# A change to a kernel

A Trainium2 kernel in raw Bass. Each change is traced through the code before it is run; then its result is given, and at the end why.

## The inputs

From the reference program:

~~~python
kernel_name = 'mk_gnn_preln_d2_gnn_r32_c69fe7'
~~~

The reference program's inputs, by name, type and shape:

~~~text
x: float32 [3125, 64]
src: int32 [103125]
dst: int32 [103125]
edge_weight: float32 [103125]
L0_gnn_W: float32 [64, 128]
L0_gnn_bn_gamma: float32 [64]
L0_gnn_bn_beta: float32 [64]
L0_gnn_bn_mean: float32 [64]
L0_gnn_bn_var: float32 [64]
L1_gnn_manifold_weights: float32 [11]
~~~

## The kernel

This version passes the check below. Parts that the changes do not touch are left out, as marked.

~~~python
from contextlib import ExitStack
import concourse.bass as bass
from concourse import mybir
F32 = mybir.dt.float32
F16 = mybir.dt.float16
I32 = mybir.dt.int32
I16 = mybir.dt.int16
ALU = mybir.AluOpType
ACT = mybir.ActivationFunctionType
AX = mybir.AxisListType
N = 3125
C = 64
P = 125
NJ = N // P
E = 103125
T = E // P
G = 11
SLOTS = 3
NG = T // G
BODY = NG // SLOTS
OH = 3
BUNDLES = [tuple(range(k, min(k + 2, G))) for k in range(0, G, 2)]
NB = len(BUNDLES)
PIECES = [(0, 6), (6, G)]
WINDOW = P
TROWS = T // G
Q_UP = 256.0
CHUNK = 500
BPC = CHUNK // P
CHUNKS = [(c * CHUNK, min(CHUNK, N - c * CHUNK)) for c in range(-(-N // CHUNK))]
NC = len(CHUNKS)
LAYERS = 10
UJ = 5
NQ = NJ // UJ
RESIDENT = (1, 4)
STREAMED = (NC - 1) * (NQ - len(RESIDENT))
RING = 3
LN_EPS = 1e-5
BN_EPS = 1e-5
NORM_EPS = 1e-8
W_UP = 512.0
RSQRT_MAGIC = float(0x5F3759DF)
A_HI = 2.0 ** -11
H_UP = 4096.0
UNSCALE = 1.0 / (W_UP * A_HI * H_UP)
def gnn_kernel(nc, x_d, src_d, dst_d, ew_d, w_d, gamma_d, beta_d, mean_d, var_d, mix_d, out_d):
    p_d = nc.dram_tensor("p_rows", (N, C), F32, kind="Internal").ap()
    q_d = nc.dram_tensor("q_rows", (N + 1, C), F32, kind="Internal").ap()
    q16_d = nc.dram_tensor("q_halves", (N, 2 * C), F16, kind="Internal").ap()
    key_d = nc.dram_tensor("key_rows", (T, P), F32, kind="Internal").ap()
    adj_d = nc.dram_tensor("adjacency", (N * N + 2 * P, 1), F32, kind="Internal").ap()
    adj_rows = adj_d[0:N * N, :].rearrange("(j p d) o -> p j (d o)", p=P, d=N)
    split_d = nc.dram_tensor("split_units", (STREAMED, P, UJ * 2 * CHUNK), F16, kind="Internal").ap()
    ctx = ExitStack()
    with ctx:
        def sb(name, shape, dt):
            return ctx.enter_context(nc.sbuf_tensor(name, shape, dt))
        def sem(name):
            return ctx.enter_context(nc.semaphore(name))
        ps = [ctx.enter_context(nc.psum_tensor(f"bank{b}", [128, 512], F32)) for b in range(8)]
# ... lines 61 to 66 left out
        UNIT = UJ * 2 * CHUNK
        LAST = NJ * 2 * P
        n_res = (NC - 1) * len(RESIDENT)
        ARENA = (n_res + RING) * UNIT + LAST
# ... lines 71 to 77 left out
        def carve(shape, dt):
            n = 1
            for s in shape:
                n *= s
            halves = n if dt in (F16, I16) else 2 * n
            at[0] += at[0] % 2
            v = arena[:, at[0]:at[0] + halves]
            at[0] += halves
            assert at[0] <= ARENA
            v = v if dt == F16 else v.bitcast(dt)
            if len(shape) == 2:
                v = v.rearrange("p (a b) -> p a b", b=shape[1])
            return v
        src_f = carve([T], F32)
        dst_f = carve([T], F32)
        w_up = carve([T], F32)
        key_f = carve([T], F32)
        to_spare = carve([T], F32)
        in_window = carve([T], F32)
        cols = carve([T], F32)
        q_index = carve([T], I32)
        w16 = carve([T, 2], F16)
        window_node = carve([NG], F32)
        first_node = carve([NG], F32)
        first_i = carve([NG], I32)
        outside = carve([NG], I32)
        iota16 = carve([N + 1], I16)
        onehot = [carve([N + 1], F16) for _ in range(OH)]
        ident = carve([P], F32)
        ones = carve([P], F32)
        before = carve([2, P], F16)
        iota_sq = carve([P], I32)
        spare_i = carve([1], I32)
        spare_f = carve([1], F32)
        row_f = carve([1], F32)
        rows_at = at[0]
        keyrow = [carve([G, P], F32) for _ in range(SLOTS)]
        dstrow = [carve([G, P], I32) for _ in range(SLOTS)]
        rows = [arena[:, rows_at + k * 2 * G * P:rows_at + (k + 1) * 2 * G * P].bitcast(F32)
                .rearrange("p (a b) -> p a b", b=P) for k in range(6)]
        src_row_i, dst_row_i, w_row, src_row, dst_row, key_row = rows
        src_row_i, dst_row_i = src_row_i.bitcast(I32), dst_row_i.bitcast(I32)
        pick_dst = [carve([G, P], F16) for _ in range(SLOTS)]
        REP = sum((2 * len(b) - 1) * P for b in BUNDLES)
        repeat = [carve([REP], F16) for _ in range(SLOTS)]
        count = carve([G], F32)
        shift = carve([G], F32)
        src_x = [carve([G], I32) for _ in range(SLOTS)]
        q_x = carve([G], I32)
        adj_x = [carve([G], I32) for _ in range(SLOTS)]
        src_c = [carve([G], F32) for _ in range(SLOTS)]
        key_c = carve([G], F32)
# ... lines 130 to 132 left out
        w_sum = [carve([G], F32) for _ in range(SLOTS)]
        q_window = [carve([2 * C], F16) for _ in range(SLOTS)]
        gathers_at = at[0]
        p_g = [carve([G, C], F32) for _ in range(SLOTS)]
# ... lines 137 to 152 left out
        halves_sb = [sb(f"halves_sb{k}", [128, CHUNK], F32) for k in range(2)]
        stat = [sb(f"stat{k}", [P, NJ], F32) for k in range(4)]
        square = sb("square", [P, BPC * C], F32)
        h_new = sb("h_new", [P, BPC * C], F32)
        n_sq = [sb(f"n_sq{k}", [P, BPC], F32) for k in range(2)]
        n_eps = [sb(f"n_eps{k}", [P, BPC], F32) for k in range(2)]
        n_tanh = [sb(f"n_tanh{k}", [P, BPC], F32) for k in range(2)]
        factor = [sb(f"factor{k}", [P, BPC], F32) for k in range(2)]
        iota_fold = halves_sb[1][:, 0:C].bitcast(I32)
        fold_b = halves_sb[0][:, 0:C]
        edges_loaded, x_loaded, bn_loaded, mix_loaded, w_loaded = (
            sem(n) for n in ("edges_loaded", "x_loaded", "bn_loaded", "mix_loaded", "w_loaded"))
        iotas_ready, ident_ready, zeros_ready = sem("iotas_ready"), sem("ident_ready"), sem("zeros_ready")
        zero_filled = sem("zero_filled")
        key_ready, rows_turned, columns_copied, columns_ready, key_stored = (
            sem(n) for n in ("key_ready", "rows_turned", "columns_copied", "columns_ready", "key_stored"))
        firsts_ready, firsts_spread, inside_ready, inside_summed, windows_ready = (
            sem(n) for n in ("firsts_ready", "firsts_spread", "inside_ready", "inside_summed", "windows_ready"))
        window_made, window_out = sem("window_made"), sem("window_out")
        q_ready, q_step, q_landed = sem("q_ready"), sem("q_step"), sem("q_landed")
        h0_ready, h0_turned, h0t_copied = sem("h0_ready"), sem("h0_turned"), sem("h0t_copied")
        w_turned, w_folded, pq_made, pq_ready, pq_stored = (
            sem("w_turned"), sem("w_folded"), sem("pq_made"), sem("pq_ready"), sem("pq_stored"))
        dve_step = sem("dve_step")
        keyrow_loaded = [sem(f"keyrow_loaded{s}") for s in range(SLOTS)]
        gathered = [sem(f"gathered{s}") for s in range(SLOTS)]
        keyrow_free, bundles_begun, groups_begun, repeat_ready, repeat_out, prep_ready = (
            sem("keyrow_free"), sem("bundles_begun"), sem("groups_begun"), sem("repeat_ready"), sem("repeat_out"), sem("prep_ready"))
        scattered = sem("scattered")
        pre_ready, msg_hi_ready, msg_ready = sem("pre_ready"), sem("msg_hi_ready"), sem("msg_ready")
        msg_done = sem("msg_done")
        pq_copied = sem("pq_copied")
        onehot_ready, onehot_free = sem("onehot_ready"), sem("onehot_free")
        out0_ready, out0_copied, out0_turned, out0_added = (
            sem("out0_ready"), sem("out0_copied"), sem("out0_turned"), sem("out0_added"))
        h1_ready = sem("h1_ready")
        adj_loaded = [sem(f"adj_loaded{k}") for k in range(2)]
        adj_hi_ready, adj_split, stage_free = sem("adj_hi_ready"), sem("adj_split"), sem("stage_free")
        unit_stored = sem("unit_stored")
        streamed = [sem(f"streamed{k}") for k in range(RING)]
        unit_used = sem("unit_used")
        product_ready, bank_free, turned, squared, eps_ready, tanh_ready, new_ready, hi_ready, hh_ready = (
            sem(n) for n in ("product_ready", "bank_free", "turned", "squared", "eps_ready", "tanh_ready",
                             "new_ready", "hi_ready", "hh_ready"))
        out_stored = sem("out_stored")
        block = ctx.enter_context(nc.Block())
        units = [(c, q) for c in range(NC - 1) for q in range(NQ)]
# ... lines 200 to 206 left out
        SPLITS = [(c, q, UJ * q, UJ) for c, q in units] + [(NC - 1, 0, 0, 20), (NC - 1, 1, 20, 5)]
        def split_out(c, q):
            if c == NC - 1:
                return last_adj[:, 20 * q:20 + 5 * q]
            return res[resident_of[c, q]] if (c, q) in resident_of else ring[streamed_of[c, q] % 2]
        @block.sync
        def _(sp):
# ... lines 214 to 227 left out
            sp.dma_start(q_d[N:N + 1, :], zeros[0:1, 0:C]).then_inc(pq_stored, 16)
            sp.dma_start(q16_d.rearrange("(j p) c -> p j c", p=P), q16).then_inc(pq_stored, 16)
            sp.wait_ge(pq_stored, 64)
            sp.wait_ge(key_stored, 16)
            sp.wait_ge(columns_ready, 1)
            sp.wait_ge(windows_ready, 1)
            key_flat = key_d.rearrange("t p -> (t p)")
            with sp.Fori(0, BODY) as i:
                for s in range(SLOTS):
                    g = i * SLOTS + s
                    node = sp.value_load(first_i[0:1, bass.ds(g, 1)], min_val=0, max_val=N - WINDOW)
                    sp.wait_ge(keyrow_free, g + 1)
                    sp.dma_start(keyrow[s].rearrange("p a b -> p (a b)"),
                                 key_flat[bass.ds(g * (G * P), G * P)].partition_broadcast(P)
                                 ).then_inc(keyrow_loaded[s], 16)
                    sp.dma_start(dstrow[s].rearrange("p a b -> p (a b)"),
                                 dst_d[bass.ds(g * (G * P), G * P)].partition_broadcast(P)
                                 ).then_inc(keyrow_loaded[s], 16)
                    sp.wait_ge(window_out, g * 2 + 2)
                    sp.dma_start(q_window[s], q16_d[bass.ds(node, WINDOW), :]).then_inc(keyrow_loaded[s], 16)
            sp.wait_ge(scattered, 16 * T + 16)
            sp.wait_ge(hh_ready, NC)
            for k, (c, q, j0, nj) in enumerate(SPLITS):
                d0, nd = CHUNKS[c]
                if k >= 2:
                    sp.wait_ge(stage_free, k - 1)
                sp.dma_start(stage[k % 2][:, 0:nj * nd].rearrange("p (j d) -> p j d", d=nd),
                             adj_rows[:, j0:j0 + nj, d0:d0 + nd]).then_inc(adj_loaded[k % 2], 16)
            sp.wait_ge(unit_stored, 16 * STREAMED)
            sp.wait_ge(stage_free, len(SPLITS))
            with sp.Fori(0, LAYERS // 2) as i:
                for v in range(2 * STREAMED):
                    sp.wait_ge(unit_used, i * (2 * STREAMED) + (v + 1))
                    sp.dma_start(ring[v % RING].rearrange("p j h d -> p (j h d)"),
                                 split_d[v % STREAMED]).then_inc(streamed[v % RING], 16)
            sp.wait_ge(hh_ready, NC * (LAYERS + 1))
            sp.dma_start(out_d.rearrange("(j p) c -> p j c", p=P), z_acc[:]).then_inc(out_stored, 16)
            sp.wait_ge(out_stored, 16)
        @block.gpsimd
        def _(pool):
            nc.gpsimd.iota(iota16, pattern=[[1, N + 1]], base=0, channel_multiplier=0).then_inc(iotas_ready, 1)
            nc.gpsimd.iota(iota_sq, pattern=[[1, P]], base=0, channel_multiplier=-1).then_inc(iotas_ready, 1)
            nc.gpsimd.iota(spare_i, pattern=[[1, 1]], base=N * N, channel_multiplier=1).then_inc(iotas_ready, 1)
            nc.gpsimd.iota(iota_fold, pattern=[[1, C]], base=0, channel_multiplier=-1).then_inc(iotas_ready, 1)
            pool.sem_inc(bundles_begun, 2 * NB)
            pool.wait_ge(zeros_ready, 1)
            nc.gpsimd.dma_start(adj_d[N * N:N * N + 2 * P, :].rearrange("(p a) o -> p (a o)", a=2), zeros[:, 0:2]
                                ).then_inc(scattered, 16)
            pool.wait_ge(pq_stored, 64)
            pool.wait_ge(windows_ready, 1)
            pool.wait_ge(zero_filled, 16 * NJ)
            def group(i, s):
                pool.wait_ge(prep_ready, i * SLOTS + (s + 1))
                pool.sem_inc(groups_begun, 1)
                for bundle in BUNDLES:
                    for k in bundle:
                        nc.gpsimd.indirect_dma_start(
                            out=p_g[s][:, k, :], out_offset=None, in_=p_d,
                            in_offset=bass.IndirectOffsetOnAxis(ap=src_x[s][:, k:k + 1], axis=0)
                        ).then_inc(gathered[s], 16)
                    pool.wait_ge(scattered, i * (SLOTS * G * 16) + (s * G + bundle[0]) * 16 + 16)
                    pool.sem_inc(bundles_begun, 1)
                    for k in bundle:
                        nc.gpsimd.indirect_dma_start(
                            out=adj_d, out_offset=bass.IndirectOffsetOnAxis(ap=adj_x[s][:, k:k + 1], axis=0),
                            in_=w_sum[s][:, k:k + 1], in_offset=None, compute_op=ALU.add).then_inc(scattered, 16)
                g = i * SLOTS + s
                some_outside = pool.value_load(outside[0:1, bass.ds(g, 1)], min_val=0, max_val=G * P)
                with pool.If(some_outside > 0):
                    nc.gpsimd.tensor_copy(q_x, q_index[:, bass.ds(g * G, G)]).then_inc(q_step, 1)
                    pool.wait_ge(q_step, 1)
                    pool.sem_clear(q_step)
                    pool.wait_ge(gathered[s], i * (16 * G) + 16 * G)
                    pool.sem_inc(groups_begun, 1)
                    for k in range(G):
                        nc.gpsimd.indirect_dma_start(
                            out=p_g[s][:, k, :], out_offset=None, in_=q_d,
                            in_offset=bass.IndirectOffsetOnAxis(ap=q_x[:, k:k + 1], axis=0),
                            compute_op=ALU.add).then_inc(q_landed, 16)
                    pool.wait_ge(q_landed, 16 * G)
                    pool.sem_clear(q_landed)
                pool.sem_inc(q_ready, 1)
            with nc.gpsimd.Fori(0, BODY) as i:
                for s in range(SLOTS):
                    group(i, s)
        @block.scalar
        def _(act):
            act.sem_inc(window_out, 2 * SLOTS)
            act.wait_ge(zeros_ready, 1)
            for j in range(NJ):
                nc.scalar.dma_start(adj_rows[:, j, :], zeros).then_inc(zero_filled, 16)
            def window_rows(g, s, piece):
                k0, k1 = PIECES[piece]
                act.wait_ge(window_made, g * 2 + (piece + 1))
                if piece == 0:
                    nc.scalar.activation(later[s], ps[7][0:P, REP_AT:REP_AT + 2 * G], ACT.Copy).then_inc(repeat_out, 1)
                nc.scalar.activation(msg[s][:, k0:k1, :],
                                     ps[7][0:P, 0:(k1 - k0) * C].rearrange("p (k c) -> p k c", c=C),
                                     ACT.Copy, scale=1.0 / Q_UP).then_inc(window_out, 1)
            def message(g, s):
                act.wait_ge(pre_ready, g + 1)
                nc.scalar.activation(msg[s], msg[s], ACT.Silu).then_inc(msg_done, 1)
                act.wait_ge(msg_done, g + 1)
                nc.scalar.activation(msg16[s][:, :, 0:C], msg[s], ACT.Copy).then_inc(msg_hi_ready, 1)
# ... lines 332 to 338 left out
            for s in range(SLOTS):
                g = (BODY - 1) * SLOTS + s
                if g + 1 < NG:
                    window_rows(g + 1, (s + 1) % SLOTS, 0)
                message(g, s)
                if g + 1 < NG:
                    window_rows(g + 1, (s + 1) % SLOTS, 1)
            act.wait_ge(out0_ready, 1)
            for c, (d0, nd) in enumerate(CHUNKS):
                if c >= 2:
                    act.wait_ge(out0_turned, c - 1)
                nc.scalar.activation(halves_sb[c % 2][:, 0:nd], ps[c][:, 0:nd], ACT.Copy).then_inc(out0_copied, 1)
            act.wait_ge(h1_ready, 1)
            nc.scalar.activation(hh[0][0][:, :, 0:C], norm_c, ACT.Copy, scale=H_UP).then_inc(hi_ready, 1)
# ... lines 353 to 368 left out
            act.wait_ge(unit_stored, 16 * STREAMED)
            act.sem_inc(bank_free, NC)
            with nc.scalar.Fori(0, LAYERS // 2) as i:
                for half in range(2):
                    for c, (d0, nd) in enumerate(CHUNKS):
# ... lines 374 to 376 left out
                        act.wait_ge(product_ready, k + 1)
                        nc.scalar.activation(halves_sb[b][:, 0:nd], ps[ACC[c]][:, 0:nd], ACT.Copy,
                                             scale=UNSCALE).then_inc(bank_free, 1)
                        act.wait_ge(turned, k + 1)
                        nc.scalar.activation(square[:, 0:w], ps[TURN[c]][0:P, 0:w], ACT.Square).then_inc(squared, 1)
                        act.wait_ge(eps_ready, k + 1)
                        nc.scalar.activation(n_tanh[b][:, 0:nd // P], n_eps[b][:, 0:nd // P],
# ... lines 384 to 390 left out
        def _(dve):
            done = [0]
            def link(ins):
                done[0] += 1
                ins.then_inc(dve_step, 1)
                dve.wait_ge(dve_step, done[0])
            def rsqrt(did, y, t, v):
                yi = y.bitcast(I32)
                did(nc.vector.tensor_scalar(yi, v.bitcast(I32), 1, None, ALU.logical_shift_right))
                did(nc.vector.tensor_scalar(yi, yi, -1.0, RSQRT_MAGIC, ALU.mult, ALU.add))
                for _ in range(3):
                    did(nc.vector.scalar_tensor_tensor(out=t, in0=y, scalar=-0.5, in1=y, op0=ALU.mult, op1=ALU.mult))
                    did(nc.vector.tensor_tensor(t, t, v, ALU.mult))
                    did(nc.vector.scalar_tensor_tensor(out=y, in0=t, scalar=1.5, in1=y, op0=ALU.add, op1=ALU.mult))
            def layernorm_relu(x, out, sq):
                mean, var, neg, rstd = (s[:, :] for s in stat)
                wide = (lambda v: v.unsqueeze(2).to_broadcast([P, NJ, C]))
                link(nc.vector.tensor_reduce(out=mean, in_=x, axis=AX.X, op=ALU.add))
                link(nc.vector.tensor_scalar(neg, mean, -1.0 / C, None, ALU.mult))
                link(nc.vector.tensor_tensor(out, x, wide(neg), ALU.add))
                link(nc.vector.tensor_tensor(sq, out, out, ALU.mult))
                link(nc.vector.tensor_reduce(out=var, in_=sq, axis=AX.X, op=ALU.add))
                link(nc.vector.tensor_scalar(neg, var, 1.0 / C, LN_EPS, ALU.mult, ALU.add))
                rsqrt(link, rstd, mean, neg)
                link(nc.vector.tensor_tensor(sq, out, wide(rstd), ALU.mult))
                return nc.vector.tensor_scalar(out, sq, 0.0, None, ALU.max)
            dve.sem_inc(keyrow_free, SLOTS)
            nc.vector.memset(zeros, 0.0).then_inc(zeros_ready, 1)
            nc.vector.memset(zeros16, 0.0).then_inc(zeros_ready, 1)
            dve.wait_ge(x_loaded, 16)
            layernorm_relu(z_acc[:], norm_c, norm_s).then_inc(h0_ready, 1)
            dve.wait_ge(iotas_ready, 4)
            link(nc.vector.tensor_scalar(ident, iota_sq, 0.0, None, ALU.is_equal))
            nc.vector.memset(ones, 1.0)
            nc.vector.memset(before[:, 0, :], 1.0)
            nc.vector.tensor_scalar(before[:, 1, :], iota_sq, 0.0, None, ALU.is_lt)
            link(nc.vector.tensor_copy(spare_f, spare_i))
            nc.vector.tensor_scalar(row_f, spare_f, -float(N * N), None, ALU.add)
            nc.vector.tensor_scalar(fold_b, iota_fold, -float(C), None, ALU.is_equal)
            link(nc.vector.tensor_scalar(fold[:], iota_fold, 0.0, None, ALU.is_equal))
            link(nc.vector.tensor_tensor(fold[:], fold[:], fold_b, ALU.add))
            dve.sem_inc(ident_ready, 1)
            dve.wait_ge(edges_loaded, 48)
            nc.vector.tensor_copy(dst_row[0:TROWS], dst_row_i[0:TROWS])
            link(nc.vector.tensor_copy(src_row[0:TROWS], src_row_i[0:TROWS]))
            link(nc.vector.scalar_tensor_tensor(
                out=key_row[0:TROWS].rearrange("q a p -> q (a p)"),
                in0=src_row[0:TROWS].rearrange("q a p -> q (a p)"), scalar=float(N),
                in1=dst_row[0:TROWS].rearrange("q a p -> q (a p)"), op0=ALU.mult, op1=ALU.add))
            dve.sem_inc(key_ready, 1)
            for n, column in enumerate((src_f, dst_f, w_up)):
                for half, (a0, a1) in enumerate(((0, 6), (6, G))):
                    dve.wait_ge(rows_turned, 2 * n + half + 1)
                    nc.vector.tensor_copy(column[:, a0 * TROWS:a1 * TROWS],
                                          ps[2 * (n % 2) + half][0:P, 0:(a1 - a0) * TROWS]
                                          ).then_inc(columns_copied, 1)
            dve.wait_ge(columns_copied, 6)
            link(nc.vector.scalar_tensor_tensor(out=key_f, in0=src_f, scalar=float(N), in1=dst_f,
                                                op0=ALU.mult, op1=ALU.add))
            dve.sem_inc(columns_ready, 1)
            link(nc.vector.tensor_scalar(w_up, w_up, W_UP, None, ALU.mult))
            link(nc.vector.tensor_copy(w16[:, :, 0], w_up))
            link(nc.vector.tensor_tensor(w16[:, :, 1], w_up, w16[:, :, 0], ALU.subtract))
            link(nc.vector.tensor_scalar(to_spare, key_f, -1.0, spare_f, ALU.mult, ALU.add))
            second = to_spare.rearrange("p (g k) -> p g k", k=G)[:, :, 1:G:2]
            link(nc.vector.tensor_scalar(second, second, float(P), None, ALU.add))
            dve.wait_ge(firsts_spread, 1)
            link(nc.vector.tensor_scalar(first_node, ps[4][0:P, 0:NG], float(N - WINDOW), None, ALU.min))
            nc.vector.tensor_copy(first_i, first_node)
            nc.vector.tensor_scalar(window_node, first_node, row_f, None, ALU.add)
            grouped = (lambda v: v.rearrange("p (g k) -> p g k", k=G))
            link(nc.vector.tensor_tensor(grouped(cols), grouped(dst_f),
                                         first_node.unsqueeze(2).to_broadcast([P, NG, G]), ALU.subtract))
            link(nc.vector.tensor_scalar(in_window, cols, 0.0, None, ALU.is_ge))
            link(nc.vector.scalar_tensor_tensor(out=in_window, in0=cols, scalar=float(WINDOW), in1=in_window,
                                                op0=ALU.is_lt, op1=ALU.mult))
            link(nc.vector.tensor_scalar(cols, dst_f, -1.0, float(N), ALU.mult, ALU.add))
            link(nc.vector.tensor_tensor(cols, cols, in_window, ALU.mult))
            link(nc.vector.tensor_tensor(q_index, cols, dst_f, ALU.add))
            link(nc.vector.tensor_reduce(out=first_node, in_=grouped(in_window), axis=AX.X, op=ALU.add))
            dve.sem_inc(inside_ready, 1)
            dve.wait_ge(inside_summed, 1)
            link(nc.vector.tensor_scalar(outside, ps[5][0:P, 0:NG], -1.0, float(G * P), ALU.mult, ALU.add))
            dve.sem_inc(windows_ready, 1)
            dve.wait_ge(bn_loaded, 64)
            link(nc.vector.tensor_scalar(bias, bn[:, 3, :], BN_EPS, None, ALU.add))
            rsqrt(link, inv, bn[:, 3, :], bias)
            link(nc.vector.tensor_tensor(inv, inv, bn[:, 0, :], ALU.mult))
            link(nc.vector.tensor_tensor(bias, inv, bn[:, 2, :], ALU.mult))
            link(nc.vector.tensor_tensor(bias, bn[:, 1, :], bias, ALU.subtract))
            dve.wait_ge(w_turned, 1)
            link(nc.vector.tensor_copy(w_t[0:C, :], ps[3][0:C, 0:2 * C]))
            link(nc.vector.tensor_tensor(w_t[0:C, 0:C], w_t[0:C, 0:C], w_t[0:C, C:2 * C], ALU.subtract))
            nc.vector.tensor_tensor(w_fold[0:C, 0:C], w_t[0:C, 0:C], inv[0:C], ALU.mult).then_inc(w_folded, 1)
            nc.vector.tensor_tensor(w_fold[0:C, C:2 * C], w_t[0:C, C:2 * C], inv[0:C], ALU.mult).then_inc(w_folded, 1)
            for c, (d0, nd) in enumerate(CHUNKS):
                dve.wait_ge(h0_turned, c + 1)
                nc.vector.tensor_copy(h0t[0:C, d0:d0 + nd], ps[4 + c % 2][0:C, 0:nd]).then_inc(h0t_copied, 1)
            for c, (d0, nd) in enumerate(CHUNKS):
                dve.wait_ge(pq_made, c + 1)
                nj = nd // P
                got = ps[6 + c % 2][0:P, 0:nj * 2 * C].rearrange("p (j c) -> p j c", c=2 * C)
                nc.vector.tensor_tensor(pq[:, d0 // P:d0 // P + nj, 0:C], got[:, :, 0:C],
                                        bias.unsqueeze(1).to_broadcast([P, nj, C]), ALU.add)
                link(nc.vector.tensor_copy(pq[:, d0 // P:d0 // P + nj, C:2 * C], got[:, :, C:2 * C]))
                dve.sem_inc(pq_copied, 1)
            link(nc.vector.tensor_scalar(q16[:, :, 0:C], pq[:, :, C:2 * C], Q_UP, None, ALU.mult))
            link(nc.vector.scalar_tensor_tensor(out=q16[:, :, C:2 * C], in0=pq[:, :, C:2 * C], scalar=Q_UP,
                                                in1=q16[:, :, 0:C], op0=ALU.mult, op1=ALU.subtract))
            dve.sem_inc(pq_ready, 1)
            STEPS0 = 6
            base0 = done[0]
            def prep(g, slot_turn, s, step0):
                step = [0]
                def did(ins):
                    step[0] += 1
                    ins.then_inc(dve_step, 1)
                    dve.wait_ge(dve_step, step0 + step[0])
                own = bass.ds(g * G, G)
                dve.wait_ge(bundles_begun, g * NB + 1)
                nc.vector.tensor_copy(w16_c[s], w16[:, own, :])
                nc.vector.tensor_copy(src_x[s], src_f[:, own])
                nc.vector.tensor_copy(src_c[s], src_f[:, own])
                nc.vector.tensor_copy(node_c, window_node[:, bass.ds(g, 1)])
                did(nc.vector.tensor_copy(key_c, key_f[:, own]))
                dve.wait_ge(keyrow_loaded[s], slot_turn * 48 + 48)
                at = 0
                for bundle in BUNDLES:
                    for n, k in enumerate(bundle):
# ... lines 520 to 526 left out
                        at += w
                did(nc.vector.tensor_scalar(pick_dst[s], dstrow[s], node_c, None, ALU.is_equal))
                dve.sem_inc(keyrow_free, 1)
                dve.sem_inc(repeat_ready, 1)
                did(nc.vector.scalar_tensor_tensor(out=shift, in0=count, scalar=1.0, in1=to_spare[:, own],
                                                   op0=ALU.min, op1=ALU.mult))
# ... lines 533 to 535 left out
                did(nc.vector.tensor_tensor(w_sum[s], w_up[:, own], shift, ALU.add))
                dve.sem_inc(prep_ready, 1)
                assert step[0] == STEPS0
            def use(g, slot_turn, s, step0):
# ... lines 540 to 552 left out
            S = STEPS0
# ... lines 554 to 578 left out
            link(nc.vector.scalar_tensor_tensor(out=hh[0][0][:, :, C:2 * C], in0=norm_c, scalar=H_UP,
                                                in1=hh[0][0][:, :, 0:C], op0=ALU.mult, op1=ALU.subtract))
            link(nc.vector.tensor_scalar(hh[0][1], hh[0][0], A_HI, None, ALU.mult))
            dve.sem_inc(hh_ready, NC)
            for k, (c, q, j0, nj) in enumerate(SPLITS):
                nd = CHUNKS[c][1]
# ... lines 585 to 589 left out
                dve.wait_ge(adj_split, k + 1)
                dve.sem_inc(stage_free, 1)
            base1 = done[0]
            STEPS = 17
            with nc.vector.Fori(0, LAYERS // 2) as i:
                for half in range(2):
                    layer = i * 2 + (half + 1)
                    for c, (d0, nd) in enumerate(CHUNKS):
# ... lines 598 to 603 left out
                        def did(ins):
                            step[0] += 1
                            ins.then_inc(dve_step, 1)
                            dve.wait_ge(dve_step, i * (2 * NC * STEPS) + (base1 + kk * STEPS + step[0]))
# ... lines 608 to 613 left out
                        did(nc.vector.tensor_tensor(n_tanh[b][:, 0:nj], factor[b][:, 0:nj], n_sq[b][:, 0:nj],
                                                    ALU.mult))
                        nc.vector.tensor_scalar(n_eps[b][:, 0:nj], n_tanh[b][:, 0:nj], NORM_EPS, None,
                                                ALU.add).then_inc(eps_ready, 1)
                        dve.wait_ge(eps_ready, k + 1)
                        did(nc.vector.reciprocal(n_sq[b][:, 0:nj], n_eps[b][:, 0:nj]))
                        dve.wait_ge(tanh_ready, k + 1)
                        did(nc.vector.tensor_tensor(factor[b][:, 0:nj], n_tanh[b][:, 0:nj], n_sq[b][:, 0:nj],
                                                    ALU.mult))
                        nc.vector.tensor_tensor(new, ps[TURN[c]][0:P, 0:w].rearrange("p (j c) -> p j c", c=C),
                                                factor[b][:, 0:nj].unsqueeze(2).to_broadcast([P, nj, C]),
                                                ALU.mult).then_inc(new_ready, 1)
                        dve.wait_ge(new_ready, k + 1)
                        zc = z_acc[:, d0 // P:d0 // P + nj, :]
                        nc.vector.scalar_tensor_tensor(out=zc, in0=new, scalar=mix[:, bass.ds(layer, 1)], in1=zc,
                                                       op0=ALU.mult, op1=ALU.add)
                        dve.wait_ge(hi_ready, k + 2)
                        hi = hh[1 - half][0][:, d0 // P:d0 // P + nj, :]
                        did(nc.vector.scalar_tensor_tensor(out=hi[:, :, C:2 * C], in0=new, scalar=H_UP,
                                                           in1=hi[:, :, 0:C], op0=ALU.mult, op1=ALU.subtract))
                        did(nc.vector.tensor_scalar(hh[1 - half][1][:, d0 // P:d0 // P + nj, :], hi, A_HI, None,
                                                    ALU.mult))
                        dve.sem_inc(hh_ready, 1)
                        assert step[0] == STEPS
        @block.tensor
        def _(pe):
            pe.wait_ge(ident_ready, 1)
            pe.wait_ge(key_ready, 1)
            for n, row in enumerate((src_row, dst_row, w_row)):
                for half, (a0, a1) in enumerate(((0, 6), (6, G))):
                    if n == 2:
                        pe.wait_ge(columns_copied, half + 1)
                    for a in range(a0, a1):
                        last = nc.tensor.transpose(ps[2 * (n % 2) + half][0:P, (a - a0) * TROWS:(a - a0 + 1) * TROWS],
                                                   row[0:TROWS, a, :], ident[0:TROWS, 0:TROWS])
                    last.then_inc(rows_turned, 1)
            pe.wait_ge(columns_ready, 1)
            nc.tensor.matmul(ps[4][0:P, 0:NG], ones[0:1, :], dst_f[0:1, 0:T:G], start=True,
                             stop=True).then_inc(firsts_spread, 1)
            pe.wait_ge(inside_ready, 1)
            nc.tensor.matmul(ps[5][0:P, 0:NG], ones, first_node, start=True, stop=True).then_inc(inside_summed, 1)
            pe.wait_ge(windows_ready, 1)
            pe.wait_ge(w_loaded, 16)
            for h in range(2):
                last = nc.tensor.transpose(ps[3][0:C, h * C:(h + 1) * C], w_nat[0:C, h * C:(h + 1) * C],
                                           ident[0:C, 0:C])
            last.then_inc(w_turned, 1)
            pe.wait_ge(h0_ready, 1)
            for c, (d0, nd) in enumerate(CHUNKS):
                if c >= 2:
                    pe.wait_ge(h0t_copied, c - 1)
                for u in range(nd // P):
                    last = nc.tensor.transpose(ps[4 + c % 2][0:C, u * P:(u + 1) * P], norm_c[:, d0 // P + u, :], ident)
                last.then_inc(h0_turned, 1)
            pe.wait_ge(w_folded, 2)
            pe.wait_ge(h0t_copied, NC)
            for c, (d0, nd) in enumerate(CHUNKS):
                if c >= 2:
                    pe.wait_ge(pq_copied, c - 1)
                for u in range(nd // P):
                    last = nc.tensor.matmul(ps[6 + c % 2][0:P, u * 2 * C:(u + 1) * 2 * C],
                                            h0t[0:C, d0 + u * P:d0 + (u + 1) * P], w_fold[0:C, :],
                                            start=True, stop=True)
                last.then_inc(pq_made, 1)
            pe.wait_ge(zeros_ready, 2)
            pe.wait_ge(pq_ready, 1)
            for c, (d0, nd) in enumerate(CHUNKS):
                nc.tensor.matmul(ps[c][:, 0:nd], zeros16[:, 0:128], zeros16[:, 128:128 + nd], start=True, stop=False)
            pe.sem_inc(onehot_free, OH)
            def sum_repeats(g, s):
                pe.wait_ge(repeat_ready, g + 1)
                at = 0
                for bundle in BUNDLES:
                    starts = []
                    for n in range(len(bundle)):
                        starts.append(at)
                        at += (n + 1) * P
                    for m, k in enumerate(bundle):
                        for n in range(m, len(bundle)):
                            nc.tensor.matmul(
                                ps[7][0:P, REP_AT + 2 * k:REP_AT + 2 * k + 2],
                                repeat[s][:, starts[n] + m * P:starts[n] + (m + 1) * P],
                                w16_c[s][:, bundle[n], :], start=(n == m), stop=(n == len(bundle) - 1))
            def window_rows(g, s, piece):
                k0, k1 = PIECES[piece]
                for k in range(k0, k1):
                    for h in range(2):
                        last = nc.tensor.matmul(ps[7][0:P, (k - k0) * C:(k - k0 + 1) * C], pick_dst[s][:, k, :],
                                                q_window[s][:, h * C:(h + 1) * C], start=(h == 0), stop=(h == 1))
                last.then_inc(window_made, 1)
            def second_piece(g, s):
                pe.wait_ge(window_out, g * 2 + (1 + 2 * SLOTS))
                window_rows(g, s, 1)
            def add_messages(g, s, tiles):
                pe.wait_ge(msg_ready, g + 1)
                for k in tiles:
                    pe.wait_ge(onehot_ready, g * G + (k + 1))
                    for c, (d0, nd) in enumerate(CHUNKS):
                        last = nc.tensor.matmul(ps[c][:, 0:nd], msg16[s][:, k, :],
                                                onehot[(s * G + k) % OH][:, d0:d0 + nd], start=False, stop=False)
                    last.then_inc(onehot_free, 1)
            def group(g, s, last_group):
                n = (s + 1) % SLOTS
                if not last_group:
                    pe.wait_ge(window_out, g * 2 + (2 + 2 * SLOTS))
                    sum_repeats(g + 1, n)
                    window_rows(g + 1, n, 0)
                add_messages(g, s, range(0, 6))
                if not last_group:
                    second_piece(g + 1, n)
                add_messages(g, s, range(6, G))
            sum_repeats(0, 0)
            window_rows(0, 0, 0)
            second_piece(0, 0)
            with nc.tensor.Fori(0, BODY - 1) as i:
                for s in range(SLOTS):
                    group(i * SLOTS + s, s, False)
            for s in range(SLOTS):
                g = (BODY - 1) * SLOTS + s
                group(g, s, g + 1 == NG)
            for c, (d0, nd) in enumerate(CHUNKS):
                last = nc.tensor.matmul(ps[c][:, 0:nd], zeros16[:, 0:128], zeros16[:, 128:128 + nd],
                                        start=False, stop=True)
            last.then_inc(out0_ready, 1)
            for c, (d0, nd) in enumerate(CHUNKS):
                pe.wait_ge(out0_copied, c + 1)
                for u in range(nd // P):
                    last = nc.tensor.matmul(ps[c][0:P, u * C:(u + 1) * C], halves_sb[c % 2][:, u * P:(u + 1) * P],
                                            fold[:], start=True, stop=True)
                last.then_inc(out0_turned, 1)
            pe.sem_inc(unit_used, RING)
            pe.wait_ge(adj_split, len(SPLITS))
            def turn(c, k, b):
                pe.wait_ge(bank_free, k + (NC + 1))
                for u in range(CHUNKS[c][1] // P):
                    last = nc.tensor.matmul(ps[TURN[c]][0:P, u * C:(u + 1) * C], halves_sb[b][:, u * P:(u + 1) * P],
                                            fold[:], start=True, stop=True)
                last.then_inc(turned, 1)
            with nc.tensor.Fori(0, LAYERS // 2) as i:
                for half in range(2):
                    for c, (d0, nd) in enumerate(CHUNKS):
                        kk = half * NC + c
                        k = i * (2 * NC) + kk
                        pe.wait_ge(bank_free, k + (NC + 1 - (3 if 3 <= c < NC - 1 else 4 if c < 3 else NC)))
                        for j in range(NJ):
                            if c == 0 and j % BPC == 0:
                                pe.wait_ge(hh_ready, i * (2 * NC) + (half * NC + j // BPC + 1))
                            q, jj = j // UJ, j % UJ
                            if c == NC - 1:
# ... lines 763 to 765 left out
                            else:
                                v = half * STREAMED + streamed_of[c, q]
                                a = ring[v % RING][:, jj]
                                if jj == 0:
                                    pe.wait_ge(streamed[v % RING],
                                               i * (2 * STREAMED // RING * 16) + 16 * (v // RING + 1))
                            for part in range(2):
                                last = nc.tensor.matmul(ps[ACC[c]][:, 0:nd], hh[half][part][:, j, :], a[:, part, :],
                                                        start=(j == 0 and part == 0),
                                                        stop=(j == NJ - 1 and part == 1))
                            if (c, q) in streamed_of and jj == UJ - 1:
                                last.then_inc(unit_used, 1)
                            if j == 12 and c > 0:
                                turn(c - 1, k - 1, (kk - 1) % 2)
                        last.then_inc(product_ready, 1)
                    turn(NC - 1, k, kk % 2)
REP_AT = 400
ACC = [0, 1, 2, 0, 1, 2, 3]
TURN = [4, 5, 6, 4, 5, 6, 7]
_INS = ['x', 'src', 'dst', 'edge_weight', 'L0_gnn_W', 'L0_gnn_bn_gamma', 'L0_gnn_bn_beta', 'L0_gnn_bn_mean',
        'L0_gnn_bn_var', 'L1_gnn_manifold_weights']
def kernel(**inputs):
# ... lines 788 to 793 left out
    for name in _INS:
        a = _np.ascontiguousarray(inputs[name])
        arrays[f"in_{name}_dram"] = a
        args.append(nc.dram_tensor(f"in_{name}_dram", a.shape, _mybir.dt.from_np(a.dtype), kind="ExternalInput").ap())
    args.append(nc.dram_tensor("out_0_dram", (N, C), _mybir.dt.float32, kind="ExternalOutput").ap())
# ... lines 799 to 802 left out
~~~

## The check

Each version is built for the chip and then run in the instruction-level simulator with its race detector on. The run must end, and the outputs must be finite and agree with the reference within bounds. A version can fail by a data race, a semaphore race, a deadlock, NaN or inf, wrong values, a read of memory that it has not written, or a refusal by the build. The simulator fills memory that was never written with NaN and refuses most reads of bytes that still belong to an earlier tile. The race detector takes semaphore waits and drains, with what follows from them, as order. Queue order serves between TensorE's matmuls and transposes, except in the row-tile case below; on another engine it does not order a compute instruction's write after an earlier compute instruction's read, whatever the distance. It also counts as data races, when nothing orders them, two engines on one PSUM bank and 32-partition quadrant, reads included; two matmuls from different row tiles of one tiling mode into one bank and quadrant; and two Pool instructions in which different Q7 cores both read or both write the same 16 partitions, the cores being counted from each operand's start partition. A wait on an engine's compute instruction covers its earlier compute instructions. Most reads of SBUF or PSUM bytes last written under another tensor's name are refused, padding included.

## Change 1, to the kernel above

~~~diff
--- before.py
+++ after.py
@@ -22,7 +22,7 @@
 BUNDLES = [tuple(range(k, min(k + 2, G))) for k in range(0, G, 2)]
 NB = len(BUNDLES)
 PIECES = [(0, 6), (6, G)]
-WINDOW = P
+WINDOW = 20
 TROWS = T // G
 Q_UP = 256.0
 CHUNK = 500
@@ -244,7 +244,7 @@
                                  dst_d[bass.ds(g * (G * P), G * P)].partition_broadcast(P)
                                  ).then_inc(keyrow_loaded[s], 16)
                     sp.wait_ge(window_out, g * 2 + 2)
-                    sp.dma_start(q_window[s], q16_d[bass.ds(node, WINDOW), :]).then_inc(keyrow_loaded[s], 16)
+                    sp.dma_start(q_window[s][0:WINDOW, :], q16_d[bass.ds(node, WINDOW), :]).then_inc(keyrow_loaded[s], 16)
             sp.wait_ge(scattered, 16 * T + 16)
             sp.wait_ge(hh_ready, NC)
             for k, (c, q, j0, nj) in enumerate(SPLITS):
@@ -698,8 +698,8 @@
                 k0, k1 = PIECES[piece]
                 for k in range(k0, k1):
                     for h in range(2):
-                        last = nc.tensor.matmul(ps[7][0:P, (k - k0) * C:(k - k0 + 1) * C], pick_dst[s][:, k, :],
-                                                q_window[s][:, h * C:(h + 1) * C], start=(h == 0), stop=(h == 1))
+                        last = nc.tensor.matmul(ps[7][0:P, (k - k0) * C:(k - k0 + 1) * C], pick_dst[s][0:WINDOW, k, :],
+                                                q_window[s][0:WINDOW, h * C:(h + 1) * C], start=(h == 0), stop=(h == 1))
                 last.then_inc(window_made, 1)
             def second_piece(g, s):
                 pe.wait_ge(window_out, g * 2 + (1 + 2 * SLOTS))
~~~

### Trace

1. The diff, hunk by hunk.
- Hunk 1: `WINDOW` goes from 125 to 20. It feeds `max_val=N - WINDOW`, the clamp of `first_node`, the `in_window` test, and through it `q_index`, `outside` and the Pool `If`.
- Hunk 2: the SP load of `q_window[s]` fills partitions 0..19 from 20 rows of `q16_d`, with `keyrow_loaded[s]` +16.
- Hunk 3: the `window_rows` matmuls into `ps[7]` contract over partitions 0..19 of `pick_dst[s]` and `q_window[s]`.

2. Constants: T = 103125/125 = 825, NG = 75, BODY = 25, N - WINDOW = 3105.

3. Bounds of `node`. `first_node = min(ps[4], float(N - WINDOW))` gives at most 3105, equal to `max_val`. The highest read is rows 3105..3124 of `q16_d`, which has 3125 rows, stored under `sp.wait_ge(pq_stored, 64)`. In bounds.

4. Does a 20-partition DMA still bring 16? The Trainium skill, DMA: Bandwidth & Descriptors, says HWDGE uses k engines, the largest k up to 16 dividing the leading dims, and the sequencer posts the other 16 - k at once. For 20 rows k = 10; for 125 rows k = 5. Its warning: shared semaphores can pass early on partial counts. `prep` waits `slot_turn * 48 + 48`, the full sum of three DMAs: 48 at g = 0, 96 at g = 3, 1200 at g = 72. Could g + 3's loads fill g's count? They sit behind `sp.wait_ge(keyrow_free, g + 1)`; for g = 3 that needs 4, the seed of 3 plus the increment in `prep(0)`, made after its wait for 48. Closed.

5. Unwritten partitions 20..124 of `q_window[s]`: the only printed reader is the matmul, now sliced `[0:WINDOW]`. `pick_dst[s]` is written on all 125 partitions by the `is_equal`, of which 20 are read.

6. Matmul legality. `lhsT` is [20, 125], `rhs` [20, 64], both fp16 from partition 0; the output [125, 64] fp32 lies in one bank, at most 6 x 64 = 384 columns, below `REP_AT` = 400. The Trainium skill, TensorE: Matmul & The Clock Gate, says the row position follows the operands' start partition, at 0/32/64/96, and shows K below 128 running. Start 0 is legal.

7. Row tiles in bank 7. All window matmuls use row tile 0, so queue order serves among them. `sum_repeats` writes columns 400.. of the same bank just before, with 125 rows, also from partition 0 and in the full-array mode. The check counts different row tiles of one tiling mode; this pair is not that. ACT's reads stay ordered by `window_made` and `window_out`, untouched. `start=(h == 0)` clears bits only, and h = 1 follows directly.

8. Values inside the window. `node_c = first_node + p`, so `pick_dst[p, k, e]` is 1 where dst = first + p. Over p < 20 the matmul returns row dst exactly when 0 <= dst - first < 20, else zero. `in_window` uses `is_ge 0.0` and `is_lt float(WINDOW)`: the same set.

9. Values outside. `q_index = (N - dst) * in_window + dst` is N inside, dst outside. Row N of `q_d` is the zero row stored by SP. `outside = G * P - sum(in_window)` is positive exactly when an edge misses. Each edge gets its q term once, by one path.

10. Is the `If` body reached? A group has 1375 edges; the mean is 33 per node, so a dst-sorted group spans about 42 nodes. That fits 125 but not 20; unsorted input misses both. The body likely runs in nearly every group, so it needs tracing.

11. Inside the body. `q_step` goes 0, 1, waited, cleared, all on Pool. `gathered[s]` needs 176 at i = 0, 4400 at i = 24: all 11 gathers of the slot, so the accumulate follows the plain gather. Each accumulate targets its own `p_g[s][:, k, :]`; sources may repeat. `q_landed` is waited to 176 and then cleared, and that also orders the next write of `q_x` after these DMAs' index reads. `q_ready` rises after that.

12. `pool.sem_inc(groups_begun, 1)` inside the body makes the count data dependent: g + 1 without the branch, up to 2g + 2 with it. No printed line waits on `groups_begun`. A wait for g + 1 would be met by different increments, but none is printed, and the increment follows a wait that only adds order.

13. DVE's waits on `q_ready` and `gathered` lie in the left-out lines of `use`.

14. Weighing. Bounds, counts, shapes and the inside/outside split all agree. The riskiest access is the accumulate into `p_g[s]`, closed before by `pool.wait_ge(gathered[s], ...)` and after by `pool.wait_ge(q_landed, 16 * G)`. The residual risks are a semaphore race on `groups_begun` or the clears, then a bank 7 report. The forecast is a pass.

Verdict before the run: it passes the check (chance of passing: 66 in 100).

### Result

The version deadlocked.

~~~text
DeadlockException: Deadlock detected!
simulate(): machine quiescent with 7 timeline(s) still parked — deadlock:
  The program has branches, so an instruction said to be still to come may never run.
  Core 0: PL is stuck at I-645 (DMACopy, kernel.py:291): it waits for descriptor-ring space: Sem123 is 0 and must be >= 176.
  Core 0: DVE is stuck at I-1838 (EventSemaphore, just before kernel.py:543): gathered1 (Sem137) is 96 and must be >= 176. PL I-600 (DMACopy, kernel.py:284) adds 16 on each pass of its loop, and PL is stuck in that loop at I-645; 10 more instructions would add to it.
  Core 0: ACT is stuck at I-996 (Activation, kernel.py:329): pre_ready (Sem146) is 1 and must be >= 2. DVE I-1699 (TensorTensor, kernel.py:543) adds 1 on each pass of its loop, and DVE is stuck in that loop at I-1838; 5 more instructions would add to it.
  Core 0: PE is stuck at I-5562 (FusedRegOps, just before kernel.py:712): msg_ready (Sem148) is 1 and must be >= 2. DVE I-1715 (TensorTensor, kernel.py:548) adds 1 on each pass of its loop, and DVE is stuck in that loop at I-1838; 5 more instructions would add to it.
  Core 0: SP is stuck at I-5506 (FusedRegOps, just before kernel.py:247): window_out (Sem120) is 11 and must be >= 12. ACT I-977 (Activation, kernel.py:324) adds 1 on each pass of its loop, and ACT is stuck in that loop at I-996; 9 more instructions would add to it.
~~~

## Trying a fix

PL stops in group 1 at the `adj_d` scatter (kernel.py:291). It wants descriptor-ring space, shown as Sem123 at 0 and due at 176. Counting the semaphores in declaration order from `window_out` (Sem120) makes Sem123 `q_landed`. The 11 accumulates of group 0 raised it to 16 * 11 = 176, then `pool.sem_clear(q_landed)` zeroed it before the ring had reclaimed their entries. DVE's `gathered1` at 96 is six gathers, three bundles; the others follow. `WINDOW = 20` set this off by making `outside` positive, so the `If` body ran. Step 11 accepted the clear. One repair is a count that only rises. Taken branches cannot be counted statically, so the body runs in every group: inside edges have index N, the zero row. `q_step` counts likewise, although no DMA raises it.

~~~diff
--- before.py
+++ after.py
@@ -293,18 +293,14 @@
                             in_=w_sum[s][:, k:k + 1], in_offset=None, compute_op=ALU.add).then_inc(scattered, 16)
                 g = i * SLOTS + s
-                some_outside = pool.value_load(outside[0:1, bass.ds(g, 1)], min_val=0, max_val=G * P)
-                with pool.If(some_outside > 0):
-                    nc.gpsimd.tensor_copy(q_x, q_index[:, bass.ds(g * G, G)]).then_inc(q_step, 1)
-                    pool.wait_ge(q_step, 1)
-                    pool.sem_clear(q_step)
-                    pool.wait_ge(gathered[s], i * (16 * G) + 16 * G)
-                    pool.sem_inc(groups_begun, 1)
-                    for k in range(G):
-                        nc.gpsimd.indirect_dma_start(
-                            out=p_g[s][:, k, :], out_offset=None, in_=q_d,
-                            in_offset=bass.IndirectOffsetOnAxis(ap=q_x[:, k:k + 1], axis=0),
-                            compute_op=ALU.add).then_inc(q_landed, 16)
-                    pool.wait_ge(q_landed, 16 * G)
-                    pool.sem_clear(q_landed)
+                nc.gpsimd.tensor_copy(q_x, q_index[:, bass.ds(g * G, G)]).then_inc(q_step, 1)
+                pool.wait_ge(q_step, i * SLOTS + (s + 1))
+                pool.wait_ge(gathered[s], i * (16 * G) + 16 * G)
+                pool.sem_inc(groups_begun, 1)
+                for k in range(G):
+                    nc.gpsimd.indirect_dma_start(
+                        out=p_g[s][:, k, :], out_offset=None, in_=q_d,
+                        in_offset=bass.IndirectOffsetOnAxis(ap=q_x[:, k:k + 1], axis=0),
+                        compute_op=ALU.add).then_inc(q_landed, 16)
+                pool.wait_ge(q_landed, i * (SLOTS * G * 16) + (s + 1) * (G * 16))
                 pool.sem_inc(q_ready, 1)
             with nc.gpsimd.Fori(0, BODY) as i:
~~~

`q_landed` now rises by 176 per group to 13200 and never falls, below the 13216 that `scattered` already reaches, so a ring wait on a landed DMA is met. `q_step` rises to 75. A group wholly inside adds only the zero row. The remaining risks are a left-out line that depends on `groups_begun`, and a second fault in later groups that the deadlock hid, such as one in the row count of the matmuls into bank 7. Chance of passing: 82 in 100.

The patched version passed the check.

The run confirms that the deadlock goes once `q_landed` only rises; the patched version was not run on a chip. The patch cures the fault. "Taken branches cannot be counted statically" does not force the unconditional body: a count of the groups whose `outside` is positive might be kept at run time. Given up is the skip for groups wholly inside the window, and no printed line now reads `outside`. Neither the `q_step` change nor the removal of the `If` was tested alone.

## Why change 1 failed

The rule comes from the message: ring space is regained by waiting on earlier Pool DMAs' completion semaphore, so a clear can make that wait unmeetable. The clear also stands in the passing kernel, likely protected by `outside` being 0 in every group at `WINDOW = P` (not run). The Trainium skill, Debugging Trainium Hangs, names descriptor overflow on the Pool queue as a hang; whether this clear does harm on a chip is unsettled.

The trace in hindsight. Step 10 judged that the branch likely runs in nearly every group. Step 11 stopped short: "`q_landed` is waited to 176 and then cleared, and that also orders the next write of `q_x`". It assumed that the printed wait was the only user of that count. It did not ask what else depends on a Pool DMA's completion semaphore while Pool keeps issuing.

The printed code showed the contrast. `gathered[s]` and `scattered` are waited with growing targets, and `q_landed` is the only DMA semaphore that a printed line clears. It is cleared inside a loop that issues 33 Pool DMAs per group when the branch is taken. Step 14 listed "the clears" only as a possible semaphore race and cited the wait on `q_landed` as closing the risk.

The counts 1200, 4400, k = 10 and 42 nodes hold. The patched version keeps both other suspects, the second `groups_begun` increment (now made in every group) and the bank 7 matmuls, and the simulator accepts them.

To carry over. Wherever Pool goes on issuing DMAs, check for a `sem_clear` on the completion semaphore of earlier Pool-issued DMAs, also in a branch that only a changed constant brings to run. In the simulator a later Pool DMA can wait for ring space on that semaphore's old value and never proceed.
